# A change to a kernel

A Trainium2 kernel in raw Bass. Each change is traced through the code before it is run; then its result is given, and at the end why.

## The inputs

From the reference program:

~~~python
kernel_name = 'mk_decoder_preln_d1_seqx_r8_0eb1ec'
~~~

The reference program's inputs, by name, type and shape:

~~~text
x: float32 [32, 56, 128]
ctx_1024: float32 [32, 1500, 128]
L0_attn_W_ih: float32 [80, 128]
L0_attn_W_hh: float32 [80, 20]
L0_attn_b_ih: float32 [80]
L0_attn_b_hh: float32 [80]
L0_attn_W_mu: float32 [3, 20]
L0_attn_b_mu: float32 [3]
L0_attn_W_sig: float32 [1, 20]
L0_attn_b_sig: float32 [1]
L0_xattn_WQ: float32 [128, 1024]
L0_xattn_WK: float32 [128, 1024]
L0_xattn_WV: float32 [128, 1024]
L0_xattn_WO: float32 [1024, 128]
L0_xattn_bO: float32 [128]
L0_ffn_W_router: float32 [128, 4]
L0_ffn_W1: float32 [4, 128, 512]
L0_ffn_b1: float32 [4, 512]
L0_ffn_Wo: float32 [512, 128]
L0_ffn_bo: float32 [128]
L0_ffn_ln_gamma: float32 [128]
L0_ffn_ln_beta: float32 [128]
~~~

## The kernel

This version passes the check below. Parts that the changes do not touch are left out, as marked.

~~~python
from contextlib import ExitStack
import concourse.bass as bass
from concourse import mybir
F32 = mybir.dt.float32
F32R = mybir.dt.float32r
I32 = mybir.dt.int32
ALU = mybir.AluOpType
ACT = mybir.ActivationFunctionType
AX = mybir.AxisListType
def decoder_layer(nc, x, ctx_1024, W_ih, W_hh, b_ih, b_hh, W_mu, b_mu, W_sig, b_sig,
                  WQ, WK, WV, WO, bO, W_router, W1, b1, Wo, bo, ln_gamma, ln_beta, out):
    B, S, D = x.shape
    L = ctx_1024.shape[1]
    PE = W_hh.shape[1]
    NB = W_mu.shape[0]
    E, _, FF = W1.shape
    DK = 64
    H = WQ.shape[1] // DK
    TOK = 2 * S
    PAIRS = B // 2
    CH = 12
    CR = L // CH
    HQ = H * S
    HALF = HQ // 2
    HB = H // 2
    RB = HQ // 128
    MP = 3
    MC = L // MP
    TG = CH // MP
    SCALE = 1.0 / DK ** 0.5
    G4 = 4
# ... lines 32 to 37 stand in the diff
    with ExitStack() as stack:
        def sb(name, shape, dt=F32):
            return stack.enter_context(nc.sbuf_tensor(name, shape, dt))
        ps = stack.enter_context(nc.psum_tensor("ps", [128, 8, 512], F32))
        score_ps = [ps[0:CR, 2 * n:2 * n + 2, 0:HALF] for n in range(2)]
        usum_ps = ps[:, 4:6, 0:HALF]
# ... lines 44 to 47 left out
        xT = sb("xT", [D, PAIRS, TOK])
        ident = sb("ident", [128, 128])
        ones = sb("ones", [128, 128])
        ones_r = sb("ones_r", [128, 128], F32R)
# ... lines 52 to 59 left out
        pick_e = sb("pick_e", [E, E, 128], F32R)
# ... lines 61 to 67 left out
        ctx_in = [r[0:CR, :].rearrange("p (c d) -> p c d", c=CH) for r in ctx_raw]
        ctx_hi = [sb(f"ctx_hi{n}", [CR, CH, D], F32R) for n in range(2)]
        ctx_lo = [sb(f"ctx_lo{n}", [CR, CH, D], F32R) for n in range(2)]
        ctxT_hi = [sb(f"ctxT_hi{n}", [D, L], F32R) for n in range(2)]
        ctxT_lo = [sb(f"ctxT_lo{n}", [D, L], F32R) for n in range(2)]
        q_hi = [sb(f"q_hi{n}", [D, HQ], F32R) for n in range(2)]
        q_lo = [sb(f"q_lo{n}", [D, HQ], F32R) for n in range(2)]
        p_hi = [sb(f"p_hi{n}", [CR, 2, HALF], F32R) for n in range(3)]
        p_lo = [sb(f"p_lo{n}", [CR, 2, HALF], F32R) for n in range(3)]
# ... lines 77 to 85 left out
        at = [0]
        def cut(size, parts=128):
            at[0] += size
            assert at[0] <= ARENA
            return arena[0:parts, at[0] - size:at[0]]
        neg_max = [cut(HQ).rearrange("p (a b) -> p a b", a=2) for n in range(2)]
        probs = [cut(HQ, CR).rearrange("p (a b) -> p a b", a=2) for n in range(3)]
        prob_sum = cut(2 * HQ, CR).rearrange("p (h b q) -> p h b q", h=H, b=2)
        u_sum = cut(2 * HQ).rearrange("p (h b q) -> p h b q", h=H, b=2)
        q_stage = cut(2 * HQ).rearrange("p (b h q) -> p b h q", b=2, h=H)
        first_sum = q_stage[0:CR, 0]
        at[0] = 0
        W = PAIRS * TOK
        gauss_d = cut(W, TOK).rearrange("p (k i) -> p k i", k=PAIRS)
        gauss_w = cut(W, TOK).rearrange("p (k i) -> p k i", k=PAIRS)
# ... lines 101 to 116 stand in the diff
        mu = cut(S, B)
        sig = cut(S, B)
        sig2 = cut(S, B)
        inv2s = cut(S, B)
        jp1 = cut(S, B)
        pick_b = cut(TOK, B).rearrange("p (b j) -> p b j", b=2)
        pick_k = cut(PAIRS, B)
        mu_l = cut(TOK, B).rearrange("p (b j) -> p b j", b=2)
        inv_l = cut(TOK, B).rearrange("p (b j) -> p b j", b=2)
# ... lines 126 to 131 left out
        pick_e_in = cut(E * 128, E).rearrange("p (e c) -> p e c", e=E)
        jp1_int = cut(S, B).bitcast(I32)
# ... lines 134 to 139 left out
        at[0] = 0
        inter = [cut(MB * GT).rearrange("p (m t) -> p m t", m=MB) for n in range(2)]
        at[0] = 9 * HQ
        yT_sb = [cut(GT) for n in range(2)]
        at[0] = 11 * HQ
        seen = cut(PAIRS, TOK)
# ... lines 146 to 154 left out
        w1_lo = [ctxT_lo[e // 2][:, e % 2 * FF:(e % 2 + 1) * FF] for e in range(E)]
        b1_r = ctx_hi[0][0:E, 0:8, :].rearrange("p c d -> p (c d)").rearrange("p (n f) -> p n f", n=2)
        onehotT = [ctx_lo[0][0:E, :, :].rearrange("p c d -> p (c d)")[:, q * GT:(q + 1) * GT] for q in range(GROUPS - 1)] + [
            ctx_hi[0][0:E, 8:CH, :].rearrange("p c d -> p (c d)")[:, 0:GT]]
# ... lines 159 to 167 stand in the diff
            "norm_in norm_done gaussT_ps gaussT_sb self_attn_ps x1_done bO_added "
            "turned_w turned_w_sb folded folded_sb bits_set "
            "ctx_hi_done ctx_lo_done ctxT_ps ctxT_hi_done ctxT_lo_done q_ps q_staged q_hi_done q_lo_done "
            "max_ps max_read max_found diag_done spread_ps neg_done seeded scored prob_done prob_hi_done prob_hi_dve "
            "prob_lo_done prob_added weighted u_act u_dve sums_ps recip_done projected head_added x2_done "
            "pick_e_made pick_e_sb rows_ps rows_copied logit_ps logits_read onehot_step onehot_made onehotT_ps onehotT_sb "
# ... lines 174 to 176 left out
        def need(eng, name, value):
            if not isinstance(value, int) or value > 0:
                eng.wait_ge(s[name], value)
        PLACES = ("m.mm mssm ssmm mmpm m.pm mmpm m.pm mqmm mqqt ..dd qt.. t...",
                  "m.mm mm.m mm.m mm.. m.m. m.m. m.mt m.m. m.mt ..dd .... .t..")
        LAST_POWERS = (1, 2, 4)
        LAST_PLACES = ".... .... .x.. .x.. .... .x.l .l.. .l.. .... .o.o o... ..kk"
        PIECES = {"k": "mask", "x": "tokens", "l": "logits", "o": "onehot", "m": "max", "d": "spread", "t": "turn", "s": "sums", "p": "project", "q": "query"}
# ... lines 185 to 193 left out
        def side_work(i, k):
            first = isinstance(i, int) and i == 0
            last = isinstance(i, int) and i == PAIRS - 1
            skipped = ""
            words = LAST_PLACES if last and k == 1 else PLACES[k]
            if last:
                skipped += "tq"
            if first:
                skipped += "sp"
            rows, count = [], dict.fromkeys(PIECES, 0)
            for slot, word in enumerate(words.split()):
                for place, letter in enumerate(word):
                    if letter != "." and letter not in skipped:
                        rows.append(((slot, place), PIECES[letter], count[letter], SIDE + len(rows) % 2))
                        count[letter] += 1
            return rows
        def bank_read(what, which, i, k):
            nb = 2 * i + k + 1
            return {"turn": ("ctxT_lo_done", MP * (nb + 1) + which + 1), "max": ("max_read", RB * MP * nb + which + 1),
                    "spread": ("neg_done", 2 * nb + which + 1), "sums": ("recip_done", 4 * (i - 1) + which + 1),
                    "project": ("head_added", H * (i - 1) + 4 * (which + 1)), "query": ("q_staged", 4 * (i + 1) + which + 1),
                    "tokens": ("xT_sb", 2 * GROUPS + which + 1), "logits": ("logits_read", which + 1),
                    "onehot": ("onehotT_sb", which + 1), "mask": ("masked", which + 1)}[what]
        def side_banks(i, k):
# ... lines 218 to 222 left out
            rows = []
            for place, what, which, bank in side_work(i, k):
                rows.append((place, what, which, bank, before[bank]))
                before[bank] = bank_read(what, which, i, k)
            return rows
        def slot_work(i, k, j, places=range(4)):
            return [(what, which, bank) for (slot, place), what, which, bank in side_work(i, k) if slot == j and place in places]
# ... lines 230 to 239 left out
        FOLD_BANK = 4
        SELF_BANK = (4, 5, 0, 1)
        TOKEN_BANKS = ((4, 5, 6, 7), (2, 3, 4, 5), (0, 1, 2, 3))
        block = stack.enter_context(nc.Block())
# ... lines 244 to 258 stand in the diff
            sp.dma_start(wo_raw[:], WO.rearrange("(c p) n -> p c n", p=128)).then_inc(s["attn_w_in"], 16)
            sp.dma_start(bO_row[:], bO.rearrange("(a n) -> a n", a=1)).then_inc(s["attn_w_in"], 16)
            sp.dma_start(ctx_in[0], ctx_1024[0].rearrange("(p c) d -> p c d", p=CR)).then_inc(s["ctx_in0"], 16)
            sp.dma_start(b1_sb[:], b1).then_inc(s["ffn_w_in"], 16)
            sp.dma_start(wo_sb[:], Wo.rearrange("(m p) n -> p m n", p=128)).then_inc(s["ffn_w_in"], 16)
            sp.dma_start(wr_sb[:], W_router).then_inc(s["ffn_w_in"], 16)
            for n, row in enumerate((ln_gamma, ln_beta)):
                sp.dma_start(rows_sb[:, n, :], row.rearrange("(a n) -> a n", a=1)).then_inc(s["ffn_w_in"], 16)
            sp.dma_start(bo_sb[:], bo.rearrange("(d a) -> d a", a=1)).then_inc(s["ffn_w_in"], 16)
            need(sp, "turned_w", H // 2)
            sp.dma_start(ctx_in[1], ctx_1024[1].rearrange("(p c) d -> p c d", p=CR)).then_inc(s["ctx_in1"], 16)
            sp.dma_start(w1_sb[:], W1.rearrange("e h i -> h e i")).then_inc(s["ffn_w_in"], 16)
            out_k = out.rearrange("b s d -> (b s) d").rearrange("(k p) d -> p k d", p=TOK)
            for g in range(GROUPS):
                need(sp, "out_made", g + 1)
                sp.dma_start(out_k[:, G4 * g:G4 * g + G4, :], o_sb[:, g % 2]).then_inc(s[f"out_stored{g % 2}"], 16)
            for n in range(2):
                sp.wait_ge(s[f"out_stored{n}"], 16 * (GROUPS // 2))
# ... lines 277 to 286 stand in the diff
            pool.wait_ge(s["identity_made"], 1)
            g.affine_select(out=ident[:], in_=ident[:], compare_op=ALU.not_equal, fill=1.0, base=0,
                            pattern=[[-1, 128]], channel_multiplier=1).then_inc(s["identity_made"], 1)
            g.memset(ones[:], 1.0).then_inc(s["ones_made"], 1)
            g.memset(minus_half[:], -0.5).then_inc(s["minus_made"], 1)
            def power(count, q):
                tiles = slice(G4 * q, G4 * q + G4)
# ... lines 294 to 325 left out
            g.memset(pick_e_in, 0.0).then_inc(s["pick_e_made"], 1)
            pool.wait_ge(s["pick_e_made"], 1)
            g.affine_select(out=pick_e_in, in_=pick_e_in, compare_op=ALU.not_equal, fill=1.0, base=0,
                            pattern=[[-1, E], [0, 128]], channel_multiplier=1).then_inc(s["pick_e_made"], 1)
            def context_halves(i, k, part):
                nb, chunks = 2 * i + k, slice(PC * part, PC * part + PC)
                need(pool, f"ctx_in{k}", 16 * (i + 1))
                need(pool, "weighted", CH * (nb - 1))
                g.tensor_tensor(ctx_hi[k][:, chunks, :], ctx_in[k][:, chunks, :], ones[0:CR, None, :].to_broadcast((CR, PC, D)), ALU.mult).then_inc(s["ctx_hi_done"], 1)
                need(pool, "ctx_hi_done", CP * nb + part + 1)
                g.tensor_tensor(ctx_lo[k][:, chunks, :], ctx_in[k][:, chunks, :], ctx_hi[k][:, chunks, :].bitcast(F32),
                                ALU.subtract).then_inc(s["ctx_lo_done"], 1)
            for part in range(CP):
                context_halves(0, 0, part)
            for q in range(GROUPS):
                tiles = slice(G4 * q, G4 * q + G4)
# ... lines 342 to 347 left out
            def expert_halves(e):
                need(pool, "scored", CH * (B - 1 + e // 2))
                g.tensor_tensor(w1_hi[e], w1_sb[:, e, :], ones[:, None, :].to_broadcast((128, MB, 128)), ALU.mult).then_inc(s["w1_hi_done"], 1)
                need(pool, "w1_hi_done", e + 1)
                g.tensor_tensor(w1_lo[e], w1_sb[:, e, :], w1_hi[e].bitcast(F32), ALU.subtract).then_inc(s["w1_lo_done"], 1)
            def period(i, k):
                b = 2 * i + k
                for j in range(1, CH):
# ... lines 356 to 369 left out
                    if isinstance(i, int) and i == PAIRS - 1 and k == 1:
                        if j in LAST_POWERS:
                            power(3, LAST_POWERS.index(j))
                        elif j == 7:
                            pool.wait_ge(s["ffn_w_in"], 16 * 7)
                            expert_halves(0)
                        elif j == 9:
# ... lines 377 to 381 left out
            for n in range(GROUPS):
                tiles = slice(G4 * n, G4 * n + G4)
                pool.wait_ge(s["y_var"], n + 1)
                g.tensor_tensor(rstd[:, tiles], veps[:, tiles], minus_half[:, 0:G4], ALU.pow).then_inc(s["y_pow"], 1)
        @block.tensor
# ... lines 387 to 396 stand in the diff
                    m = tr(ps[:, banks[q], t * TOK:(t + 1) * TOK], xnorm[:, G4 * q + t, :], ident[0:TOK, 0:TOK])
# ... lines 398 to 412 stand in the diff
                first, last = isinstance(it, int) and it == 0, isinstance(it, int) and it == ITERS - 1
# ... lines 414 to 432 stand in the diff
                if f == 0:
                    pe.wait_ge(s["attn_w_in"], 80)
                need(pe, "turned_w_sb", f - 1)
                for n, w in enumerate((wq_raw, wk_raw, wv_raw)):
                    m = tr(ps[:, SIDE + f % 2, n * D:(n + 1) * D], w[:, f * D:(f + 1) * D], ident[:])
                m.then_inc(s["turned_w"], 1)
            def fold(f):
                need(pe, "turned_w_sb", f + 1)
                need(pe, "folded_sb", 2 * f)
                for n in range(2):
                    part = slice(DK * n, DK * n + DK)
                    mm(ps[:, FOLD_BANK + n, 0:D], wT_sb[part, f % 2, 0, :], wT_sb[part, f % 2, 1, :], start=True, stop=True)
                    m = mm(ps[:, FOLD_BANK + n, D:2 * D], wT_sb[part, f % 2, 2, :], wo_raw[part, f, :], start=True, stop=True)
                m.then_inc(s["folded"], 1)
            def router_logits(q, bank):
                if q == 0:
                    pe.wait_ge(s["ffn_w_in"], 16 * 7)
                pe.wait_ge(s["xT_sb"], 2 * GROUPS + q + 1)
                for t in range(G4):
                    m = mm(ps[0:TOK, bank, t * E:(t + 1) * E], xT[:, G4 * q + t, :], wr_sb[:], start=True, stop=True)
                m.then_inc(s["logit_ps"], 1)
            def turn_onehot(q, bank):
                pe.wait_ge(s["onehot_made"], GROUPS - 1 if q < GROUPS - 1 else GROUPS)
                for t in range(G4):
                    m = tr(ps[0:E, bank, t * TOK:(t + 1) * TOK], onehot[:, (G4 * q + t) * E:(G4 * q + t + 1) * E], ident[0:TOK, 0:TOK])
                m.then_inc(s["onehotT_ps"], 1)
            def spread_mask(n, e):
# ... lines 460 to 462 left out
                mm(ps[:, mask_bank(e), 0:GT], pick_e[:, e, :], onehotT[n], start=True, stop=True).then_inc(s["mask_ps"], 1)
            def side(what, which, bank, i, k):
                nk, nb = 1 - k, 2 * i + k + 1
                if what == "turn":
                    if which == 0:
                        need(pe, f"ctx_in{k}", 16 * (i + 2))
                    for c in range(TG):
                        m = tr(ps[:, bank, c * CR:(c + 1) * CR], ctx_in[k][:, which * TG + c, :], ident[0:CR, 0:CR])
                    m.then_inc(s["ctxT_ps"], 1)
                elif what == "max":
                    block_, part = which // MP, which % MP
                    if which == 0:
                        need(pe, "q_hi_done", nb + 1)
                    if which < MP:
                        need(pe, "ctxT_hi_done", MP * nb + part + 1)
                    mm(ps[:, bank, 0:MC], q_hi[nk][:, block_ * 128:(block_ + 1) * 128], ctxT_hi[nk][:, part * MC:(part + 1) * MC],
                       start=True, stop=True).then_inc(s["max_ps"], 1)
                elif what == "spread":
                    if which == 0:
                        need(pe, "diag_done", nb + 1)
                    mm(ps[:, bank, 0:HALF], ones_r[:], max_diag[:, which * HALF:(which + 1) * HALF],
                       start=True, stop=True).then_inc(s["spread_ps"], 1)
                elif what == "sums":
                    if which == 0:
                        need(pe, "prob_added", (CH - 1) * (nb - 1))
                    for n in range(4):
                        m = mm(ps[0:TOK, bank, n:n + 1], prob_sum[:, 4 * which + n].rearrange("p b q -> p (b q)"), ones[0:CR, 0:1], start=True, stop=True)
                    m.then_inc(s["sums_ps"], 1)
                elif what == "project":
# ... lines 492 to 494 left out
                    for n in range(4):
                        h = 4 * which + n
                        m = mm(ps[0:TOK, bank, n * D:(n + 1) * D], u_sum[:, h].rearrange("p b q -> p (b q)"), vo_w[:, h, :], start=True, stop=True)
                    m.then_inc(s["projected"], 1)
                elif what == "tokens":
                    turn_tokens((bank,) * GROUPS, 3, which)
                elif what == "logits":
                    router_logits(which, bank)
                elif what == "onehot":
                    turn_onehot(which, bank)
                elif what == "mask":
                    spread_mask(0, which)
                elif what == "query":
                    for n in range(4):
                        m = mm(ps[:, bank, n * TOK:(n + 1) * TOK], qk_w[:, 4 * which + n, :],
                               xT[:, bass.ds(i + 1, 1), :].rearrange("p k t -> p (k t)"), start=True, stop=True)
# ... lines 511 to 514 left out
                    fold(u - 1)
            def beside_last(u):
                if u == 0:
                    fold(H // 2 - 1)
# ... lines 519 to 526 stand in the diff
            lstm_steps(ITERS - 1, beside_last)
            need(pe, "h_ready", S)
            head(ITERS - 1, U8 - 1).then_inc(s["head_ready"], 1)
            pe.wait_ge(s["rows_picked"], 1)
            pe.wait_ge(s["picks_made"], 6)
            mm(ps[0:TOK, 3, 0:PAIRS], mu_l.rearrange("p b j -> p (b j)"), pick_k, start=True, stop=True)
            mm(ps[0:TOK, 3, PAIRS:2 * PAIRS], inv_l.rearrange("p b j -> p (b j)"), pick_k, start=True, stop=True)
            mm(ps[0:TOK, 3, 128:128 + D], ones[0:1, 0:TOK], bO_row[:], start=True, stop=True).then_inc(s["pick_ps"], 1)
            def turn_gauss(q):
                pe.wait_ge(s["gauss_ready"], q + 1)
                for t in range(G4):
                    m = tr(ps[0:TOK, q, t * TOK:(t + 1) * TOK], gauss_w[:, G4 * q + t, :], ident[0:TOK, 0:TOK])
                m.then_inc(s["gaussT_ps"], 1)
            def self_attention(q):
                pe.wait_ge(s["gaussT_sb"], q + 1)
                for t in range(G4):
                    m = mm(ps[0:TOK, SELF_BANK[q], t * D:(t + 1) * D], gauss_wT[:, G4 * q + t, :], xnorm[:, G4 * q + t, :], start=True, stop=True)
# ... lines 544 to 550 left out
            pe.wait_ge(s["xT_sb"], GROUPS + 1)
            for u in range(4):
                need(pe, "ctxT_lo_done", 2 * MP)
                if u > 1:
                    need(pe, "q_staged", u - 1)
# ... lines 556 to 571 stand in the diff
            def scores(b, k, j, half):
                if half == 0:
                    if j == 0:
                        need(pe, "q_lo_done", b + 1)
                        need(pe, "ctxT_lo_done", MP * (b + 1))
                    need(pe, "seeded", CH * b + j + 1)
                rows, cols = slice(j * CR, (j + 1) * CR), slice(half * HALF, (half + 1) * HALF)
                for cx, q in ((ctxT_hi, q_hi), (ctxT_hi, q_lo), (ctxT_lo, q_hi)):
                    m = mm(score_ps[j % 2][:, half, :], cx[k][:, rows], q[k][:, cols], start=False, stop=True, skip_group_check=True)
                if half == 1:
                    m.then_inc(s["scored"], 1)
            def weigh(b, k, j, half):
# ... lines 584 to 589 left out
                for n, (cx, p) in enumerate(((ctx_hi, p_hi), (ctx_hi, p_lo), (ctx_lo, p_hi))):
                    m = mm(usum_ps[:, half, :], cx[k][:, j, :], p[j % 3][:, half, :], start=(j == 0 and n == 0), stop=(j == CH - 1 and n == 2))
# ... lines 592 to 595 left out
            def period(i, k):
                b = 2 * i + k
                first = isinstance(i, int) and i == 0 and k == 0
                last = isinstance(i, int) and i == PAIRS - 1 and k == 1
# ... lines 600 to 605 left out
                for j in range(CH):
                    ahead = (b, k, j + 1) if j + 1 < CH else (b + 1, 1 - k, 0)
                    behind = (b, k, j - 1) if j else (b - 1, 1 - k, CH - 1)
                    for half in range(2):
                        if j + 1 < CH or not last:
# ... lines 611 to 617 left out
            for half in range(2):
                weigh(B - 1, 1, CH - 1, half)
            def hidden(n, e):
# ... lines 621 to 623 left out
                for m_ in range(MB):
                    cols, o_ps = slice(m_ * 128, (m_ + 1) * 128), ps[:, m_, 0:GT]
                    if e == 0:
                        need(pe, "hid_act", MB * (n - 1) + m_ + 1)
                        for half in range(2):
                            mm(o_ps, b1_r[:, half, cols], onehotT[n], start=(half == 0), stop=False)
                    for w, x_half in ((w1_hi[e], 0), (w1_lo[e], 0), (w1_hi[e], 1)):
                        last = e == E - 1 and x_half == 1
                        m = mm(o_ps, w[:, cols], expert_x[e][:, x_half, :], start=False, stop=last)
                    if e == E - 1:
                        m.then_inc(s["hid_ps"], 1)
                    elif m_ == MB - 1:
                        m.then_inc(s["expert_used"], 1)
            def output(n):
                if n == 0:
                    pe.wait_ge(s["xT_sb"], 3 * GROUPS)
                need(pe, "yT_sb", n)
                for m_ in range(MB):
                    need(pe, "hid_act", MB * n + m_ + 1)
                    m = mm(ps[:, YT_BANK, 0:GT], wo_sb[:, m_, :], inter[n % 2][:, m_, :], start=(m_ == 0), stop=(m_ == MB - 1))
                m.then_inc(s["yT_ps"], 1)
            def turn_output(n):
# ... lines 646 to 650 left out
                for t in range(G4):
                    m = tr(ps[0:TOK, Y_BANK, t * D:(t + 1) * D], yT_sb[n % 2][:, t * TOK:(t + 1) * TOK], ident[:])
                m.then_inc(s["y_ps"], 1)
            def last_sums(n):
                if n < 2:
                    need(pe, "u_act", B)
                    need(pe, "u_dve", B)
# ... lines 658 to 666 left out
            def spread_rows():
                need(pe, "head_added", H * PAIRS)
                mm(ps[0:TOK, Y_BANK, 0:2 * D], ones[0:1, 0:TOK], rows_sb[:].rearrange("p n d -> p (n d)"), start=True, stop=True).then_inc(s["rows_ps"], 1)
# ... lines 670 to 684 left out
            pe.wait_ge(s["prob_done"], CH * B)
# ... lines 686 to 694 left out
        def _(act):
            a = nc.scalar.activation
            ctx_pairs = ctx_1024.rearrange("(i n) (p c) d -> n p i (c d)", n=2, p=CR)
            def load_context(i, k):
                need(act, "ctx_lo_done", CP * (2 * i + k + 1))
                need(act, "ctxT_ps", MP * (2 * i + k + 1))
                act.dma_start(ctx_raw[k][0:CR, :], ctx_pairs[k, :, bass.ds(i + 1, 1), :].rearrange("p i c -> p (i c)")).then_inc(
                    s[f"ctx_in{k}"], 16)
            def copy_tokens(banks, count, q):
                need(act, "xT_ps", GROUPS * (count - 1) + q + 1)
# ... lines 705 to 726 stand in the diff
                        beside(u)
            def copy_turned(f):
                need(act, "turned_w", f + 1)
                need(act, "folded", f - 1)
                a(wT_sb[:, f % 2].rearrange("p n d -> p (n d)"), ps[:, SIDE + f % 2, 0:3 * D], ACT.Copy).then_inc(s["turned_w_sb"], 1)
            def fold_out(f):
                need(act, "folded", f + 1)
                for side_, w in enumerate((qk_w, vo_w)):
                    a(w[:, 2 * f:2 * f + 2, :], ps[:, FOLD_BANK:FOLD_BANK + 2, side_ * D:(side_ + 1) * D], ACT.Copy).then_inc(s["folded_sb"], 1)
            def turned_hi(i, k, which, bank):
                tb = 2 * (i + 1) + k
                need(act, "ctxT_ps", MP * tb + which + 1)
                a(ctxT_hi[k][:, which * MC:(which + 1) * MC], ps[:, bank, 0:MC], ACT.Copy).then_inc(s["ctxT_hi_done"], 1)
# ... lines 740 to 742 left out
                    fold_out(u - 1)
            def beside_last(u):
                if u == 1:
                    fold_out(H // 2 - 1)
# ... lines 747 to 752 stand in the diff
            act.wait_ge(s["head_read"], 1)
            a(sig, ps[0:B, 2, 0:S * (NB + 1)].rearrange("p (t n) -> p t n", n=NB + 1)[:, :, NB], ACT.Sigmoid).then_inc(s["sigma_done"], 1)
            def tiles(q):
                return slice(G4 * q, G4 * q + G4)
# ... lines 757 to 765 left out
            def copy_gauss(q):
                act.wait_ge(s["gaussT_ps"], q + 1)
                a(gauss_wT[:, tiles(q), :].rearrange("p k t -> p (k t)"), ps[0:TOK, q, 0:GT], ACT.Copy).then_inc(s["gaussT_sb"], 1)
# ... lines 769 to 777 left out
            def stage_query(i, which, bank):
                need(act, "q_ps", 4 * (i + 1) + which + 1)
                need(act, "q_lo_done", 2 * (i + 1))
                a(q_stage[:, :, 4 * which:4 * which + 4, :], ps[:, bank, 0:4 * TOK].rearrange("p (h b q) -> p b h q", h=4, b=2),
                  ACT.Copy).then_inc(s["q_staged"], 1)
            def query_hi(i, k):
                need(act, "q_staged", 4 * (i + 2))
                need(act, "scored", CH * (2 * i + k + 1))
                a(q_hi[k][:].rearrange("p (h q) -> p h q", h=H), q_stage[:, k], ACT.Copy).then_inc(s["q_hi_done"], 1)
            def negate_max(i, k, which, bank):
# ... lines 788 to 790 left out
                a(neg_max[nk][:, which, :], ps[:, bank, 0:HALF], ACT.Copy, scale=-1.0).then_inc(s["neg_done"], 1)
            def seed(b, k, j):
# ... lines 793 to 798 left out
                a(score_ps[j % 2], neg_max[k][0:CR], ACT.Copy).then_inc(s["seeded"], 1)
# ... lines 800 to 808 left out
            act.wait_ge(s["bits_set"], 1)
            seed(0, 0, 0)
            seed(0, 0, 1)
            def take_u(i, k):
# ... lines 813 to 815 left out
                a(u_sum[:, 0:HB, 1 - k, :], usum_ps[:, 0, :].rearrange("p (h q) -> p h q", h=HB), ACT.Copy).then_inc(s["u_act"], 1)
            def group_halves(n):
                if n == 0:
                    need(act, "spread_ps", 2 * B)
                need(act, "masked", E * n)
                a(xT_halves[:, 0, :], xT[:, G4 * n:G4 * n + G4, :].rearrange("d k t -> d (k t)"), ACT.Copy).then_inc(s["xT_hi_done"], 1)
            def copy_onehot(q, bank):
                need(act, "onehotT_ps", q + 1)
                a(onehotT[q], ps[0:E, bank, 0:GT], ACT.Copy).then_inc(s["onehotT_sb"], 1)
            def side_copies(i, k, j):
                for what, which, bank in slot_work(i, k, j):
                    if what == "turn":
                        turned_hi(i, k, which, bank)
                    elif what == "spread":
                        negate_max(i, k, which, bank)
                    elif what == "query":
                        stage_query(i, which, bank)
                    elif what == "tokens":
                        copy_tokens((bank,) * GROUPS, 3, which)
                    elif what == "onehot":
                        copy_onehot(which, bank)
            def period(i, k):
                b = 2 * i + k
                first = isinstance(i, int) and i == 0 and k == 0
                last = isinstance(i, int) and i == PAIRS - 1 and k == 1
                for j in range(CH):
# ... lines 842 to 855 left out
                    elif not last:
# ... lines 857 to 859 left out
                    if last and j == 9:
                        group_halves(0)
                    if last and j == 6:
                        act.wait_ge(s["ffn_w_in"], 16 * 7)
                        need(act, "weighted", CH * (B - 1))
                        a(b1_r[:, 0, :], b1_sb[:], ACT.Copy).then_inc(s["b1_hi_done"], 1)
# ... lines 866 to 884 left out
        def _(dve):
# ... lines 886 to 900 left out
            def scale(count, q):
                dve.wait_ge(s["rstd_done"], GROUPS * (count - 1) + q + 1)
                for t in range(G4 * q, G4 * q + G4):
                    m = v.tensor_scalar(xnorm[:, t, :], resid_k[:, t, :], meanvar[:, t, 0:1], rstd[:, t:t + 1], ALU.subtract, ALU.mult)
# ... lines 905 to 913 left out
            dve.wait_ge(s["x_in"], 16)
# ... lines 915 to 927 left out
            then(v.tensor_scalar(rel, i_idx, pos[:, 3:4], None, ALU.mult))
            dve.wait_ge(s["zeros_made"], 3)
            def turned_lo(i, k, which, bank):
                tb = 2 * (i + 1) + k
                part = slice(which * MC, (which + 1) * MC)
                need(dve, "ctxT_hi_done", MP * tb + which + 1)
                v.tensor_tensor(ctxT_lo[k][:, part], ps[:, bank, 0:MC], ctxT_hi[k][:, part].bitcast(F32), ALU.subtract).then_inc(s["ctxT_lo_done"], 1)
            def lstm_steps(it, beside=None):
                for u in range(U8):
# ... lines 937 to 949 stand in the diff
                if u >= 3:
                    turned_lo(-1, (u - 3) // MP, (u - 3) % MP, SIDE + (u - 1) % 2)
            lstm_steps(0)
            with dve.Fori(1, ITERS - 1) as it:
                lstm_steps(it)
            lstm_steps(ITERS - 1, beside_last)
            heads = ps[0:B, 2, 0:S * (NB + 1)].rearrange("p (t n) -> p n t", n=NB + 1)
            dve.wait_ge(s["head_ready"], 1)
            v.tensor_scalar(mu_w, heads[:, 0:NB, :], 0.0, None, ALU.max).then_inc(s["head_read"], 1)
            dve.wait_ge(s["head_read"], 1)
            then(v.scalar_tensor_tensor(mu_t, mu_w[:, 2, :], 1.0 / S, jp1, ALU.mult, ALU.mult))
            then(v.scalar_tensor_tensor(mu_b, mu_w[:, 1, :], 1.0 / S, mu_t, ALU.mult, ALU.add))
            then(v.tensor_tensor_scan(mu, mu_w[:, 0, :], mu_b, 0.0, ALU.mult, ALU.add))
            def over_b(ap):
                return ap[:, None, :].to_broadcast((B, 2, S))
            dve.wait_ge(s["sigma_done"], 1)
            dve.wait_ge(s["picks_made"], 6)
            v.tensor_tensor(mu_l, over_b(mu), pick_b, ALU.mult)
            then(v.scalar_tensor_tensor(sig2, sig, 2.0, sig, ALU.mult, ALU.mult))
            then(v.reciprocal(inv2s, sig2))
            v.tensor_tensor(inv_l, over_b(inv2s), pick_b, ALU.mult).then_inc(s["rows_picked"], 1)
# ... lines 971 to 974 left out
            def tiles(q):
                return slice(G4 * q, G4 * q + G4)
# ... lines 977 to 982 left out
            def gauss_argument(q):
                dve.wait_ge(s["gauss_sq"], q + 1)
                v.tensor_tensor(gauss_d[:, tiles(q), :], gauss_w[:, tiles(q), :], over_i(mu_tok[:, 1, :], q), ALU.mult).then_inc(s["gauss_arg"], 1)
            def gauss_mask(q):
                dve.wait_ge(s["gauss_exp"], q + 1)
                v.tensor_tensor(gauss_w[:, tiles(q), :], gauss_w[:, tiles(q), :], over_k(causal), ALU.mult).then_inc(s["gauss_ready"], 1)
# ... lines 989 to 1002 left out
            def add_self_attention(q):
                dve.wait_ge(s["norm_done"], q + 1)
                dve.wait_ge(s["self_attn_ps"], q + 1)
                for t in range(G4):
                    tile = G4 * q + t
                    m = v.scalar_tensor_tensor(resid_k[:, tile, :], ps[0:TOK, SELF_BANK[q], t * D:(t + 1) * D], wsum[:, tile:tile + 1],
                                               resid_k[:, tile, :], ALU.mult, ALU.add)
# ... lines 1010 to 1012 left out
            def query_lo(i, k):
                need(dve, "q_hi_done", 2 * (i + 1) + k + 1)
                v.tensor_tensor(q_lo[k][:].rearrange("p (h q) -> p h q", h=H), q_stage[:, k],
                                q_hi[k][:].bitcast(F32).rearrange("p (h q) -> p h q", h=H), ALU.subtract).then_inc(s["q_lo_done"], 1)
            def read_max(i, k, which, bank):
# ... lines 1018 to 1022 left out
                if which == RB * MP - 1:
# ... lines 1024 to 1028 left out
                    v.tensor_tensor(max_diag[:].rearrange("p (r c) -> p r c", r=RB), ident[:, None, :].to_broadcast((128, RB, 128)),
                                    max_all[:, :, None].to_broadcast((128, RB, 128)), ALU.mult).then_inc(s["diag_done"], 1)
# ... lines 1031 to 1084 left out
            def mask_tokens(n, e):
# ... lines 1086 to 1088 left out
                if n == 0 and e % 2:
                    dve.wait_ge(s["scored"], CH * B)
# ... lines 1091 to 1094 left out
                v.tensor_tensor(expert_x[e], xT_halves.bitcast(F32), ps[:, mask_bank(e), None, 0:GT].to_broadcast((128, 2, GT)), ALU.mult).then_inc(s["masked"], 1)
# ... lines 1096 to 1135 left out
            def period(i, k):
                b = 2 * i + k
                first = isinstance(i, int) and i == 0 and k == 0
                last = isinstance(i, int) and i == PAIRS - 1 and k == 1
# ... lines 1140 to 1260 left out
~~~

## The check

Each version is built for the chip and then run in the instruction-level simulator with its race detector on. The run must end, and the outputs must be finite and agree with the reference within bounds. A version can fail by a data race, a semaphore race, a deadlock, NaN or inf, wrong values, a read of memory that it has not written, or a refusal by the build. The simulator fills memory that was never written with NaN and refuses most reads of bytes that still belong to an earlier tile.

## Change 1, to the kernel above

~~~diff
--- before.py
+++ after.py
@@ -32,6 +32,7 @@
     MB = FF // 128
     GROUPS = PAIRS // G4
     GT = G4 * TOK
+    GP = 32
     U8 = 2 * G4
     ITERS = S // U8
     assert CR * CH == L and RB * 128 == HQ and PAIRS % G4 == 0 and S % U8 == 0
@@ -101,16 +102,18 @@
         gauss_wT = cut(W, TOK).rearrange("p (k j) -> p k j", k=PAIRS)
         lstm_h = cut(U8 * B).rearrange("p (u b) -> p u b", u=U8)
         w_in = cut(D)
-        w_hh_in = cut(PE)
-        w_head_in = cut(PE)
-        wihT = cut(4 * PE)
-        whhT = cut(4 * PE)
+        w_hh_in = cut(PE + 2)
+        w_head_in = cut(PE + 1)
+        wihT = cut(4 * GP)
+        whhT = cut(4 * GP)
         headT = cut(NB + 1)
-        gate_act = cut(4 * B, PE).rearrange("p (g b) -> p g b", g=4)
-        cell = cut(B, PE)
+        gate_act = cut(B)
+        tanh_g = cut(B, PE)
+        cell_rows = cut(B)
+        cell = cell_rows[GP:GP + PE, :]
+        cell_t = cut(B)[2 * GP:2 * GP + PE, :]
         cell_f = cut(B, PE)
         cell_i = cut(B, PE)
-        cell_t = cut(B, PE)
         mu_w = cut(NB * S, B).rearrange("p (n t) -> p n t", n=NB)
         mu_t = cut(S, B)
         mu_b = cut(S, B)
@@ -159,9 +162,9 @@
         xT_halves = max_diag[:].rearrange("p (n t) -> p n t", n=2)
         expert_x = [t[:].rearrange("p (n t) -> p n t", n=2) for t in (*q_hi, *q_lo)]
         s = {name: stack.enter_context(nc.semaphore("s_" + name)) for name in (
-            "x_in lstm_w_in bias_in attn_w_in ffn_w_in ctx_in0 ctx_in1 out_stored0 out_stored1 "
+            "x_in lstm_w_in attn_w_in ffn_w_in ctx_in0 ctx_in1 out_stored0 out_stored1 "
             "identity_made ones_made minus_made indices_made rel_made causal_made picks_made zeros_made "
-            "biased_cleared lstm_w_ps lstm_w_sb "
+            "padding_made biased_cleared lstm_w_ps lstm_w_sb "
             "ln_step ln_var rstd_done ln_done xT_ps xT_sb ones_r_made "
             "gates_ready sig_ready tanhg_ready cell_step tanhc_ready h_ready head_ready head_read "
             "sigma_done pick_ps picks_read gauss_step rows_picked gauss_diff gauss_sq gauss_arg gauss_exp gauss_ready gauss_w2 "
@@ -244,15 +247,16 @@
         @block.sync
         def _(sp):
             sp.dma_start(resid_k, x.rearrange("b s d -> (b s) d").rearrange("(k p) d -> p k d", p=TOK)).then_inc(s["x_in"], 16)
-            sp.dma_start(w_in[0:4 * PE, :], W_ih).then_inc(s["lstm_w_in"], 16)
-            sp.dma_start(w_hh_in[0:4 * PE, :], W_hh).then_inc(s["lstm_w_in"], 16)
-            sp.dma_start(w_head_in[0:NB, :], W_mu).then_inc(s["lstm_w_in"], 16)
-            sp.dma_start(w_head_in[NB:NB + 1, :], W_sig).then_inc(s["lstm_w_in"], 16)
-            need(sp, "biased_cleared", 2)
-            sp.dma_start(headT[PE:PE + 1, 0:NB], b_mu.rearrange("(a n) -> a n", a=1)).then_inc(s["bias_in"], 16)
-            sp.dma_start(headT[PE:PE + 1, NB:NB + 1], b_sig.rearrange("(a n) -> a n", a=1)).then_inc(s["bias_in"], 16)
-            sp.dma_start(whhT[PE:PE + 1, :], b_ih.rearrange("(a n) -> a n", a=1)).then_inc(s["bias_in"], 16)
-            sp.dma_start(whhT[PE + 1:PE + 2, :], b_hh.rearrange("(a n) -> a n", a=1)).then_inc(s["bias_in"], 16)
+            need(sp, "padding_made", 3)
+            for place, gate in enumerate((0, 1, 3, 2)):
+                rows, part = slice(GP * place, GP * place + PE), slice(gate * PE, (gate + 1) * PE)
+                sp.dma_start(w_in[rows, :], W_ih[part, :]).then_inc(s["lstm_w_in"], 16)
+                sp.dma_start(w_hh_in[rows, 0:PE], W_hh[part, :]).then_inc(s["lstm_w_in"], 16)
+                for n, bias in enumerate((b_ih, b_hh)):
+                    sp.dma_start(w_hh_in[rows, PE + n:PE + n + 1], bias[part].rearrange("(n a) -> n a", a=1)).then_inc(s["lstm_w_in"], 16)
+            for rows, w, bias in ((slice(0, NB), W_mu, b_mu), (slice(NB, NB + 1), W_sig, b_sig)):
+                sp.dma_start(w_head_in[rows, 0:PE], w).then_inc(s["lstm_w_in"], 16)
+                sp.dma_start(w_head_in[rows, PE:PE + 1], bias.rearrange("(n a) -> n a", a=1)).then_inc(s["lstm_w_in"], 16)
             sp.dma_start(wq_raw, WQ).then_inc(s["attn_w_in"], 16)
             sp.dma_start(wk_raw, WK).then_inc(s["attn_w_in"], 16)
             sp.dma_start(wv_raw, WV).then_inc(s["attn_w_in"], 16)
@@ -277,10 +281,13 @@
         @block.gpsimd
         def _(pool):
             g = nc.gpsimd
+            g.memset(w_in, 0.0).then_inc(s["padding_made"], 1)
+            g.memset(w_hh_in, 0.0).then_inc(s["padding_made"], 1)
+            g.memset(w_head_in, 0.0).then_inc(s["padding_made"], 1)
             g.memset(headT, 0.0).then_inc(s["biased_cleared"], 1)
             g.memset(whhT, 0.0).then_inc(s["biased_cleared"], 1)
             g.memset(lstm_h, 1.0).then_inc(s["zeros_made"], 1)
-            g.memset(cell, 0.0).then_inc(s["zeros_made"], 1)
+            g.memset(cell_rows, 0.0).then_inc(s["zeros_made"], 1)
             pool.wait_ge(s["zeros_made"], 1)
             g.memset(lstm_h[0:PE, U8 - 1, :], 0.0).then_inc(s["zeros_made"], 1)
             g.memset(ident[:], 0.0).then_inc(s["identity_made"], 1)
@@ -387,10 +394,10 @@
         def _(pe):
             mm, tr = nc.tensor.matmul, nc.tensor.transpose
             pe.wait_ge(s["identity_made"], 2)
-            pe.wait_ge(s["lstm_w_in"], 64)
-            tr(ps[:, 3, 0:4 * PE], w_in[0:4 * PE, :], ident[0:4 * PE, 0:4 * PE])
-            tr(ps[0:PE, 3, 128:128 + 4 * PE], w_hh_in[0:4 * PE, :], ident[0:4 * PE, 0:4 * PE])
-            tr(ps[0:PE, 3, 256:256 + NB + 1], w_head_in[0:NB + 1, :], ident[0:NB + 1, 0:NB + 1]).then_inc(s["lstm_w_ps"], 1)
+            pe.wait_ge(s["lstm_w_in"], 16 * 20)
+            tr(ps[:, 3, 0:128], w_in, ident[:])
+            tr(ps[0:PE + 2, 3, 128:256], w_hh_in, ident[:])
+            tr(ps[0:PE + 1, 3, 256:256 + NB + 1], w_head_in[0:NB + 1, :], ident[0:NB + 1, 0:NB + 1]).then_inc(s["lstm_w_ps"], 1)
             def turn_tokens(banks, count, q):
                 pe.wait_ge(s["ln_done"], GROUPS * (count - 1) + q + 1)
                 for t in range(G4):
@@ -398,15 +405,12 @@
                 m.then_inc(s["xT_ps"], 1)
             for q in range(GROUPS):
                 turn_tokens(TOKEN_BANKS[0], 1, q)
-            GATE = (0, 1, 3, 2)
             xT_steps = xT[:].rearrange("d k (b t) -> d t b k", b=2)
             pe.wait_ge(s["xT_sb"], 4)
             pe.wait_ge(s["lstm_w_sb"], 3)
-            pe.wait_ge(s["bias_in"], 64)
             pe.wait_ge(s["zeros_made"], 3)
-            def input_part(bank, gate, t0):
-                mm(ps[0:PE, bank, gate * 128:(gate + 1) * 128], wihT[:, GATE[gate] * PE:(GATE[gate] + 1) * PE],
-                   xT_steps[:, bass.ds(t0, G4), :, :], start=(gate == 0), stop=False, skip_group_check=True)
+            def input_part(bank, t0):
+                mm(ps[:, bank, 0:G4 * B], wihT, xT_steps[:, bass.ds(t0, G4), :, :], start=True, stop=False, skip_group_check=True)
             def head(it, u):
                 return mm(ps[0:B, 2, bass.ds((U8 * it + u) * (NB + 1), NB + 1)], lstm_h[:, u, :], headT, start=True, stop=True)
             def lstm_steps(it, beside=None):
@@ -414,19 +418,16 @@
                 for u in range(U8):
                     bank, v = u // G4, u % G4
                     need(pe, "h_ready", U8 * it + u)
-                    for gate in range(4):
-                        m = mm(ps[0:PE, bank, gate * 128 + v * B:gate * 128 + (v + 1) * B],
-                               whhT[:, GATE[gate] * PE:(GATE[gate] + 1) * PE], lstm_h[:, (u - 1) % U8, :],
-                               start=False, stop=True, skip_group_check=True)
-                    m.then_inc(s["gates_ready"], 1)
+                    mm(ps[:, bank, v * B:(v + 1) * B], whhT, lstm_h[:, (u - 1) % U8, :],
+                       start=False, stop=True, skip_group_check=True).then_inc(s["gates_ready"], 1)
                     if u:
                         head(it, u - 1)
                     elif not first:
                         head(it - 1, U8 - 1)
-                    if bank == 0:
-                        input_part(1, v, U8 * it + G4)
-                    elif not last:
-                        input_part(0, v, U8 * it + U8)
+                    if u == 0:
+                        input_part(1, U8 * it + G4)
+                    elif u == G4 and not last:
+                        input_part(0, U8 * it + U8)
                     if beside:
                         beside(u)
             def turn_weights(f):
@@ -519,8 +520,7 @@
                 elif u >= 2:
                     need(pe, "ctxT_lo_done", u - 3)
                     side("turn", (u - 2) % MP, SIDE + u % 2, -1, (u - 2) // MP)
-            for gate in range(4):
-                input_part(0, gate, 0)
+            input_part(0, 0)
             lstm_steps(0, beside_first)
             with pe.Fori(1, ITERS - 1) as it:
                 lstm_steps(it)
@@ -556,16 +556,16 @@
                 side("query", u, SIDE + u % 2, -1, 0)
             for q in range(1, GROUPS):
                 turn_tokens(TOKEN_BANKS[1], 2, q)
-            pe.wait_ge(s["xT_sb"], 2 * GROUPS)
-            for bank in range(4):
-                m = mm(ps[0:CR, bank, :], ones[:, 0:CR], xT[:].rearrange("d k t -> d (k t)")[:, 0:512], start=True, stop=True)
-            m.then_inc(s["bits_set"], 1)
             for n in range(RB * MP):
                 if n < 2:
                     need(pe, "q_staged", 4)
                 else:
                     need(pe, "max_read", n - 1)
                 side("max", n, SIDE + n % 2, -1, 1)
+            pe.wait_ge(s["xT_sb"], 2 * GROUPS)
+            for bank in range(4):
+                m = mm(ps[0:CR, bank, 0:HALF], ones_r[:, 0:CR], q_hi[0][:, 0:HALF], start=True, stop=True)
+            m.then_inc(s["bits_set"], 1)
             for n in range(2):
                 need(pe, "max_read", RB * MP)
                 side("spread", n, SIDE + (n + 1) % 2, -1, 1)
@@ -705,22 +705,18 @@
                 a(xT[:, G4 * q:G4 * q + G4, :].rearrange("d k t -> d (k t)"), ps[:, banks[q], 0:GT], ACT.Copy).then_inc(s["xT_sb"], 1)
             act.wait_ge(s["lstm_w_ps"], 1)
             need(act, "biased_cleared", 2)
-            a(wihT, ps[:, 3, 0:4 * PE], ACT.Copy).then_inc(s["lstm_w_sb"], 1)
-            a(whhT[0:PE, :], ps[0:PE, 3, 128:128 + 4 * PE], ACT.Copy).then_inc(s["lstm_w_sb"], 1)
-            a(headT[0:PE, :], ps[0:PE, 3, 256:256 + NB + 1], ACT.Copy).then_inc(s["lstm_w_sb"], 1)
-            act.wait_ge(s["pick_e_made"], 2)
-            a(pick_e[:], pick_e_in, ACT.Copy).then_inc(s["pick_e_sb"], 1)
-            act.wait_ge(s["ones_made"], 1)
-            a(ones_r[:], ones[:], ACT.Copy).then_inc(s["ones_r_made"], 1)
+            a(wihT, ps[:, 3, 0:128], ACT.Copy).then_inc(s["lstm_w_sb"], 1)
+            a(whhT[0:PE + 2, :], ps[0:PE + 2, 3, 128:256], ACT.Copy).then_inc(s["lstm_w_sb"], 1)
+            a(headT[0:PE + 1, :], ps[0:PE + 1, 3, 256:256 + NB + 1], ACT.Copy).then_inc(s["lstm_w_sb"], 1)
             for q in range(GROUPS):
                 copy_tokens(TOKEN_BANKS[0], 1, q)
             def lstm_steps(it, beside=None):
                 for u in range(U8):
                     t = U8 * it + u
-                    gates = ps[0:PE, u // G4, :].rearrange("p (g t b) -> p g t b", g=4, t=G4)[:, :, u % G4, :]
+                    gates = ps[:, u // G4, u % G4 * B:(u % G4 + 1) * B]
                     need(act, "gates_ready", t + 1)
-                    a(gate_act[:, 0:3, :], gates[:, 0:3, :], ACT.Sigmoid).then_inc(s["sig_ready"], 1)
-                    a(gate_act[:, 3, :], gates[:, 3, :], ACT.Tanh).then_inc(s["tanhg_ready"], 1)
+                    a(gate_act[0:3 * GP, :], gates[0:3 * GP, :], ACT.Sigmoid).then_inc(s["sig_ready"], 1)
+                    a(tanh_g, gates[3 * GP:3 * GP + PE, :], ACT.Tanh).then_inc(s["tanhg_ready"], 1)
                     need(act, "cell_step", 3 * t + 3)
                     a(cell_t, cell, ACT.Tanh).then_inc(s["tanhc_ready"], 1)
                     if beside:
@@ -747,6 +743,10 @@
                 elif u >= 2:
                     turned_hi(-1, (u - 2) // MP, (u - 2) % MP, SIDE + u % 2)
             lstm_steps(0, beside_first)
+            act.wait_ge(s["pick_e_made"], 2)
+            a(pick_e[:], pick_e_in, ACT.Copy).then_inc(s["pick_e_sb"], 1)
+            act.wait_ge(s["ones_made"], 1)
+            a(ones_r[:], ones[:], ACT.Copy).then_inc(s["ones_r_made"], 1)
             with act.Fori(1, ITERS - 1) as it:
                 lstm_steps(it)
             lstm_steps(ITERS - 1, beside_last)
@@ -937,13 +937,13 @@
                     t = U8 * it + u
                     need(dve, "sig_ready", t + 1)
                     need(dve, "cell_step", 3 * t)
-                    v.tensor_tensor(cell_f, gate_act[:, 1, :], cell, ALU.mult).then_inc(s["cell_step"], 1)
+                    v.tensor_tensor(cell_f, gate_act[GP:GP + PE, :], cell, ALU.mult).then_inc(s["cell_step"], 1)
                     need(dve, "tanhg_ready", t + 1)
-                    v.tensor_tensor(cell_i, gate_act[:, 0, :], gate_act[:, 3, :], ALU.mult).then_inc(s["cell_step"], 1)
+                    v.tensor_tensor(cell_i, gate_act[0:PE, :], tanh_g, ALU.mult).then_inc(s["cell_step"], 1)
                     need(dve, "cell_step", 3 * t + 2)
                     v.tensor_tensor(cell, cell_f, cell_i, ALU.add).then_inc(s["cell_step"], 1)
                     need(dve, "tanhc_ready", t + 1)
-                    v.tensor_tensor(lstm_h[0:PE, u, :], gate_act[:, 2, :], cell_t, ALU.mult).then_inc(s["h_ready"], 1)
+                    v.tensor_tensor(lstm_h[0:PE, u, :], gate_act[2 * GP:2 * GP + PE, :], cell_t, ALU.mult).then_inc(s["h_ready"], 1)
                     if beside:
                         beside(u)
             def beside_last(u):
~~~

### Trace

1. Hunks in order.
- Constant `GP = 32`.
- Arena cuts: `w_hh_in` PE+2, `w_head_in` PE+1, `wihT`/`whhT` 128 columns, `gate_act` [128,B], new `tanh_g`, `cell_rows`; `cell` at partition 32, `cell_t` at 64.
- Semaphores: `bias_in` goes, `padding_made` comes.
- SP: wait on `padding_made` 3, then per-gate weight and bias loads.
- Pool: three memsets; `cell_rows` replaces `cell`.
- PE start: waits 320; three wider transposes into bank 3.
- PE LSTM: one matmul per step, `input_part` for a whole bank at u=0 and u=4.
- PE `bits_set`: moved behind the max loop; operands `ones_r`, `q_hi[0]`.
- ACT: copies widened; `pick_e` and `ones_r` copies moved behind `lstm_steps(0)`; gate activations by partition.
- DVE: gate operands by partition.

2. Sizes. The old `gate * 128` with `G4` steps of B columns gives B=32, PAIRS=16, GROUPS=4. The m letters of `PLACES[0]` number 21 = RB*MP, so RB=7 and HQ=896. `xT_halves` and `GT` then agree with TOK=112, S=56, HALF=448, ITERS=7. Arena change: 3 + 8(32-PE) - 64 columns, as gate and cell cuts shrink from 256 to 192. That is at most a few hundred columns; lines of that layout and `ARENA` are left out, so no total can be formed.

3. Load count. Four gates with `W_ih`, `W_hh` and two biases make 16; the head loop makes 4. `pe.wait_ge(s["lstm_w_in"], 16 * 20)` is the full sum, so no partial count of in-flight DMAs is trusted. The Trainium skill's DMA page warns about intermediate counts on a shared semaphore; a full total is free of that.

4. Are the padded rows written before they are read? The first Pool instructions clear `w_in`, `w_hh_in`, `w_head_in`, each incrementing `padding_made`; SP waits 3 before any load into them. PE waits on those loads, so the clears are ordered before `tr(ps[:, 3, 0:128], w_in, ident[:])`. Every one of the 128 rows is zero or loaded. For `w_head_in`, rows 0..NB, columns 0..PE are all loaded.

5. Do the biases still land? Transposing `w_hh_in` gives rows 0..PE-1 of weights, row PE = `b_ih`, row PE+1 = `b_hh`. `a(whhT[0:PE + 2, :], ...)` follows `need(act, "biased_cleared", 2)`, so the clear of the rest precedes. `lstm_h` is 1.0 outside rows 0..PE-1, so rows PE and PE+1 add both biases and the zero rows add nothing. `headT` gains row PE from the same trick. The dropped `bias_in` wait is covered by `lstm_w_sb` 3.

6. Gate layout. Places 0,1,2,3 hold gates 0,1,3,2, i.e. i, f, o, g at partitions 0, 32, 64, 96. The sigmoid takes 0:96, all written by an M=128 matmul; padded rows give sigmoid(0). Tanh reads 96:96+PE into `tanh_g` at 0. The DVE products pair 32 with 32 (`gate_act[GP:...]`, `cell`), 0 with 0 (`tanh_g`), 0 with 0 (`cell_f`, `cell_i`), 64 with 64 (`cell_t`). The Trainium skill warns that two SBUF inputs starting in different quadrants can hang; no pair here does. Outputs at 32 and 0 are unrestricted in this respect.

7. PSUM in the LSTM. `input_part(0, 0)` writes bank 0 columns 0:128 in order t, b, k; column v*32 + batch, which matches `gates = ps[:, u // G4, u % G4 * B:...]`. Its `start=True` sets bits on all four quadrants, so each `start=False` step adds.
- it=0, u=0: step 0 reads bank 0, then bank 1 is filled with steps 4..7.
- u=4: `need(pe, "h_ready", 4)` means steps 0..3 are complete, their ACT reads included; bank 0 is refilled with steps 8..11.
- it=3, u=0: `h_ready` 24 means step 23 has been read, so bank 1 may be cleared.
- it=5, u=4: steps 48..51; it=6 refills bank 1 with 52..55 and skips bank 0.
Could the refill collide with an ACT read? While step u=4 is read in bank 1, PE is in banks 2 and 0; at u=0 ACT reads bank 0 and PE is in 2 and 1. No shared bank.

8. Reuse in the cell. The next sigmoid waits `gates_ready` t+2, which PE gives only after `h_ready` t+1, behind the last reads of `gate_act`, `tanh_g` and `cell_t`. `cell` is cleared by `g.memset(cell_rows, 0.0)`, and DVE waits `zeros_made` 3.

9. `ones_r` and `pick_e` moved later. Who could now read too early? PE's `bits_set` matmul reads `ones_r` and `q_hi[0]`. It follows `side("max", 0, ..., -1, 1)`, with nk=0, nb=0, hence `need(pe, "q_hi_done", 1)`. That increment comes from an ACT instruction long behind the `ones_r` copy; the Trainium skill calls the ScalarE queue strict FIFO, and the wait also covers `q_hi[0]`. The plain `ones` read by PE at `bO_row` comes after `h_ready` S, which needs ACT steps behind `act.wait_ge(s["ones_made"], 1)`. `pick_e` is read only by the mask work at the end. The arena region of `pick_e_in` is reused by attention buffers whose chain starts with later ACT copies.

10. Can the new order deadlock? PE now needs `q_hi_done` and all `max_read` progress before `bits_set`. ACT waits `bits_set` directly in front of `seed(0, 0, 0)`, which reads `neg_max`. Nothing stands between that wait and the seeds, so `negate_max`, and with it the first `query_hi`, must precede the wait on the same queue. The lines 800 to 808 holding those calls are left out, but the data flow fixes their side. The spread after `bits_set` needs only `diag_done` from DVE. No cycle appears.

11. Do the bits cover the scores? `score_ps` uses banks 0..3, partitions 0:CR, columns 0:HALF; the new matmul writes just those, with `start=True`. 448 columns fit a bank, and both operands are F32R. Banks 0 to 3 were last read by the gauss copies, self-attention adds and second token copies; `pe.wait_ge(s["xT_sb"], 2 * GROUPS)` still stands ahead, behind all of them. The max loop itself runs in the two side banks, which the token copies of `TOKEN_BANKS[1]` (2 to 5) do not share if `SIDE` is 6, as FOLD_BANK 4 with two banks suggests.

12. Weighing. No fault was met. The riskiest new access is the `bits_set` read of `ones_r` and `q_hi[0]`, closed by `need(pe, "q_hi_done", nb + 1)` in the first max piece. Remaining doubt lies in the left-out arena lines and in unseen waits on `ones_r_made`. The forecast is a pass.

Verdict before the run: it passes the check (chance of passing: 87 in 100).

### Result

The version passed the check.

## Why change 1 passed

A near version failed with a data race:

~~~text
RaceCondition: Serialization hazard (Pool instruction with Q7 core 2 writing SBUF partitions 32-47 then Pool instruction with Q7 core 0 writing SBUF partitions 32-47): the earlier instruction is Pool instruction #10 and engine Pool is only synchronized with Pool instructions through #4 when the current instruction issues; two Q7 cores both reading, or both writing, the same 16 SBUF partitions at the same time can corrupt data and hang the Pool engine (seen on trn2 hardware). Make the Pool engine wait for the earlier instruction's completion before it issues the current one.
Earlier instruction:
[cut]
~~~

From that version to this one:

~~~diff
--- before.py
+++ after.py
@@ -110,5 +110,6 @@
         gate_act = cut(B)
         tanh_g = cut(B, PE)
-        cell = cut(B)[GP:GP + PE, :]
+        cell_rows = cut(B)
+        cell = cell_rows[GP:GP + PE, :]
         cell_t = cut(B)[2 * GP:2 * GP + PE, :]
         cell_f = cut(B, PE)
@@ -287,5 +288,5 @@
             g.memset(whhT, 0.0).then_inc(s["biased_cleared"], 1)
             g.memset(lstm_h, 1.0).then_inc(s["zeros_made"], 1)
-            g.memset(cell, 0.0).then_inc(s["zeros_made"], 1)
+            g.memset(cell_rows, 0.0).then_inc(s["zeros_made"], 1)
             pool.wait_ge(s["zeros_made"], 1)
             g.memset(lstm_h[0:PE, U8 - 1, :], 0.0).then_inc(s["zeros_made"], 1)
~~~

The change moves `cell` to partitions starting at 32, and Pool clears it. A Pool instruction shares out partitions among its Q7 cores counting from its operand's start partition (a settled fact). A memset starting at 32 would therefore give 32-47 to core 0, while a memset starting at 0 gives them to core 2.

The line that holds is `g.memset(cell_rows, 0.0)`. `cell_rows = cut(B)` spans 128 partitions from 0, so core 2 writes 32-47 there, as in the full-height memsets before it.

The near version had `cell = cut(B)[GP:GP + PE, :]` and `g.memset(cell, 0.0)`. Its message names core 2 writing 32-47 in Pool instruction #10, then core 0 writing 32-47, with Pool synchronized only through #4. The later instruction is `g.memset(cell, 0.0)`: it is the one Pool instruction that differs between the two versions, and the only printed one that starts at partition 32. The earlier is likely the memset just before it, `g.memset(lstm_h, 1.0)`; the cut message names neither line. The first Pool wait printed after them, `pool.wait_ge(s["zeros_made"], 1)`, comes too late.

The rule comes from the message: two cores writing the same 16 partitions at once can corrupt data and hang Pool. The bytes need not overlap. The GPSIMD page supplies the basis: consecutive Pool instructions are no barrier between cores. The simulator pass does not settle the rest of the kernel on the chip.

The trace in hindsight. Step 10 is inexact in two places. Before `bits_set` PE has waited for `max_read` only up to 19 of 21, in `need(pe, "max_read", n - 1)`. The spread after it waits for `need(pe, "max_read", RB * MP)` as well as `diag_done`. Its conclusion, that no cycle appears, stands. The pass was forecast without meeting the risk that broke the near version. Step 8 took `g.memset(cell_rows, 0.0)` only as data for DVE, and step 4 ordered the new Pool memsets only against SP and PE. No step compared start partitions of neighbouring Pool instructions. Step 12 ranked the `bits_set` read riskiest instead.

The recounts hold: 16 + 4 = 20 loads, 21 m letters, cell and gate cuts from 256 to 192 columns.

Steps 2, 10 and 11 rested on left-out lines: `ARENA`, the order of `negate_max` before the seeds, and `SIDE` taken as 6. The pass settles, for the simulator, that the arena fits and that no race or deadlock arises there.

To carry over. When a buffer cleared by Pool moves to a nonzero start partition, compare its start with the Pool instructions before and after it that no wait for the earlier one's completion separates: different Q7 cores may then touch the same 16 partitions, even in different bytes.
